# A change to a kernel

A Trainium2 kernel in raw Bass. Each change is traced through the code before it is run; then its result is given, and at the end why.

## The inputs

The reference program's inputs, by name, type and shape:

~~~text
L0_attn_x: float32 [8, 512, 128]
L0_ffn_weight: float32 [128, 128]
L1_attn_w_qkv: float32 [3072, 128]
L1_attn_w_out: float32 [128, 1024]
L1_attn_b_out: float32 [128]
L1_attn_ln_g: float32 [64]
L1_attn_ln_b: float32 [64]
L1_attn_w1: float32 [16, 64]
L1_attn_b1: float32 [16]
L1_attn_w2: float32 [1, 16]
L1_attn_b2: float32 [1]
L1_ffn_attn_norm_w: float32 [128]
L1_ffn_ffn_norm_w: float32 [128]
L1_ffn_wq: float32 [128, 128]
L1_ffn_wk: float32 [32, 128]
L1_ffn_wv: float32 [32, 128]
L1_ffn_wo: float32 [128, 128]
L1_ffn_gate_w: float32 [8, 128]
L1_ffn_expert_w: float32 [8, 128, 128]
~~~

## The kernel

This version passes the check below. Parts that the changes do not touch are left out, as marked.

~~~python
import concourse.bass as bass
from concourse import mybir
from contextlib import ExitStack
FP32 = mybir.dt.float32
BF16 = mybir.dt.bfloat16
ALU = mybir.AluOpType
ACT = mybir.ActivationFunctionType
AX = mybir.AxisListType
B, S, D = 8, 512, 128
R = 4
SEG = 64
TILES = B * R
CT = 8
CHUNKS = TILES // CT
DH, HEADS = 64, 16
PROJ = 16
TOP_K = 32
NSEL = 2 * TOP_K + 2
LOWEST = -3e38
# ... lines 20 to 32 left out
class Phase:
    def __init__(self, nc, ctx, tag=""):
        self.nc, self.ctx, self.tag, self.all_sems = nc, ctx, tag, []
    def sb(self, name, shape, dt=FP32):
        return self.ctx.enter_context(self.nc.sbuf_tensor(self.tag + name, shape, dt))
    def ps(self, name, shape, dt=FP32):
        return self.ctx.enter_context(self.nc.psum_tensor(self.tag + name, shape, dt))
    def sem(self, name):
        self.all_sems.append(self.nc.alloc_semaphore(name=self.tag + name))
        return self.all_sems[-1]
# ... lines 43 to 45 left out
    def sems(self, names):
        return {n: self.sem(n) for n in names.split()}
def dilated_and_ternary_phase(nc, top, dram):
    with ExitStack() as ctx:
        ph = Phase(nc, ctx, "a_")
        sm = ph.sems(
            "s1_std s1_ostd s1_orstd s2_std s2_ostd s3_std s3_qstd s1_stats s1_mv s1_rstd s1_norm s1_n s1_nT_psum s1_nT s1_scores s1_E s1_sum s1_O s1_ostats s1_omv "
            "s1_sq s1_var s1_onorm s1_y s1_x "
# ... lines 54 to 75 stand in the diff
        small = lambda name, *shape: [ph.sb(f"{name}{c}", [128, CT, *shape]) for c in chunks]
        st, mv = small("st", 6), small("mv", 2)
        rs, nb, den, std, tmp, sc = (small(name) for name in ("rs", "nb", "den", "std", "tmp", "sc"))
        w = ph.sb("w", [128, D])
# ... lines 80 to 84 left out
        scale = ph.sb("scale", [128, 1])
        lim = ph.sb("lim", [128, 2])
        PS = [ph.ps(f"PS{c}", [128, CT, D]) for c in chunks]
        partsT = PS[-1][:, 0:2, :].bitcast(BF16).rearrange("p a (b d) -> p (a b) d", b=2)[:, 0:3, :]
# ... lines 89 to 95 stand in the diff
                  ("lower", top.lower_f), ("mask", top.mask_f))
        with nc.Block() as block:
            @block.sync
            def _(sp):
# ... lines 100 to 110 stand in the diff
                    for t in range(CT):
                        last = nc.vector.bn_stats(st[c][:, t, :], src(t))
                    last.then_inc(sm[s + "stats"], 1)
                    dve.wait_ge(sm[s + "stats"], k)
# ... lines 115 to 125 left out
                def ternary_weights():
                    dve.wait_ge(sm["loaded_first"], 16 * len(FIRST))
                    nc.vector.tensor_copy(top.ident_bf[:, :], top.ident[:, :]).then_inc(sm["ident_bf"], 1)
# ... lines 129 to 142 left out
                    nc.vector.tensor_tensor(w[:, :], pos[:, :], low[:, :], ALU.subtract).then_inc(sm["tern_full"], 1)
# ... lines 144 to 146 left out
                    nc.vector.tensor_tensor(rest[:, :], w[:, :], part[:, 0, :], ALU.subtract).then_inc(sm["rest1"], 1)
# ... lines 148 to 152 left out
                def other_weights():
                    dve.wait_ge(sm["loaded"], 16 * len(OTHERS))
                    nc.vector.tensor_reduce(
                        top.w_qmeanT[:, :], top.w_qkvT[:, 0:HEADS * DH].rearrange("p (h d) -> p d h", h=HEADS),
                        AX.X, ALU.add).then_inc(sm["mean_w"], 1)
# ... lines 158 to 175 left out
                for c in chunks:
                    dve.wait_ge(sm["s1_nT_psum"], done[c])
                    nc.vector.tensor_copy(nT[c][:, :, :], PS[c][:, :, :]).then_inc(sm["s1_nT"], 1)
# ... lines 179 to 205 left out
                for c in chunks:
                    dve.wait_ge(sm["s2_nT_psum"], done[c])
                    nc.vector.tensor_copy(nT[c][:, :, :], PS[c][:, :, :]).then_inc(sm["s2_nT"], 1)
                for c in chunks:
# ... lines 210 to 218 left out
                    nc.vector.tensor_tensor(ratio[c][:, :, :], PS[c][:, :, :],
                                            den[c][:, :].rearrange("p (t o) -> p t o", o=1).broadcast_to([128, CT, D]),
                                            ALU.mult).then_inc(sm["s2_ratio"], 1)
                    dve.wait_ge(sm["s2_ratio"], done[c])
                    nc.vector.tensor_scalar(q[c][:, :, :], ratio[c][:, :, :], ROUND, ROUND,
                                            ALU.add, ALU.subtract).then_inc(sm["s2_q"], 1)
# ... lines 225 to 254 left out
                for c in chunks:
                    dve.wait_ge(sm["s3_nT_psum"], done[c])
                    nc.vector.tensor_copy(nT[c][:, :, :], PS[c][:, :, :]).then_inc(sm["s3_nT"], 1)
                for last_c, c in staggered:
                    if c is not None:
                        dve.wait_ge(sm["s3_qm"], done[c])
# ... lines 261 to 266 stand in the diff
                    for t in range(CT):
                        last = nc.scalar.activation(dst(t), src(t), ACT.Identity, bias=nb[c][:, t:t + 1],
                                                    scale=rs[c][:, t:t + 1])
                    return last
                def deviation(s, src, c, ready, eps=True):
                    act.wait_ge(sm[ready], done[c])
                    nc.scalar.activation(std[c][:, :], src(c), ACT.Sqrt,
                                         bias=top.eps[:, :] if eps else 0.0).then_inc(sm[s + "std"], 1)
                for c in chunks:
                    act.dma_start(X[c][:, :, :], dram["x"][:, CT * c:CT * c + CT, :]).then_inc(x_in[c], 16)
# ... lines 277 to 285 left out
                for c in chunks:
                    act.wait_ge(sm["zeroed"], done[c])
                    act.wait_ge(sm["s1_scores"], done[c])
                    for a in range(2):
                        seg = slice(SEG * a, SEG * a + SEG)
                        last = nc.scalar.activation(expS[c][seg, :, seg], PS[c][seg, :, seg], ACT.Exp,
                                                    scale=float(D) ** -0.5)
# ... lines 293 to 321 left out
                for last_c, c in staggered:
                    if c is not None:
                        deviation("s3_q", variance, c, "s3_qmv")
                    if last_c is not None:
                        act.wait_ge(sm["s3_qnorm"], done[last_c])
                        normalise(lambda t: z[last_c][:, t, :], lambda t: PS[last_c][:, t, 0:DH], last_c, done[last_c])\
                            .then_inc(sm["s3_z"], 1)
                for c in chunks:
# ... lines 330 to 352 stand in the diff
                    for c in chunks:
                        pool.wait_ge(sm[s + "_y"], done[c])
                        nc.gpsimd.tensor_tensor(X[c][:, :, :], X[c][:, :, :], y[c][:, :, :], ALU.add).then_inc(sm[s + "_x"], 1)
            @block.tensor
            def _(pe):
                def transposes(dst, src, ident, n=CT):
                    for t in range(n):
                        last = nc.tensor.transpose(dst(t), src(t), ident)
                    return last
                def mm(out, lhsT, rhs, start=True, stop=True):
                    return nc.tensor.matmul(out, lhsT, rhs, start=start, stop=stop)
# ... lines 364 to 405 left out
                for c in chunks:
# ... lines 407 to 409 left out
                    for t in range(CT):
                        last = mm(PS[c][:, t, 0:DH], nT[c][:, t, :], top.w_qmeanT[:, :])
                    last.then_inc(sm["s3_qm"], 1)
                for c in chunks:
                    pe.wait_ge(sm["s3_z"], done[c])
                    transposes(lambda t: PS[c][0:DH, t, :], lambda t: z[c][:, t, :], top.ident[:, :])\
# ... lines 416 to 435 stand in the diff
            "O_psum O_out Y_psum Y")
        NQ = TILES // 16
# ... lines 438 to 444 stand in the diff
        gate = ph.sb("gate", [128, R, B])
        rank = ph.sb("rank", [128, R, B])
        rank_rows = ph.sb("rank_rows", [B, S], BF16)
        SEL = ph.sb("SEL", [128, TILES, NSEL])
# ... lines 449 to 463 left out
        P0 = ph.ps("P0", [128, 4, 512])
        P1 = ph.ps("P1", [128, 4, 512])
        HALF = HEADS // 4
# ... lines 467 to 476 stand in the diff
                for Q in range(NQ):
# ... lines 478 to 484 stand in the diff
                        dve.wait_ge(sm["replaced"], t)
                    nc.vector.max(top8[:, :], src[:, :]).then_inc(sm["top8"], 1)
                    dve.wait_ge(sm["top8"], t + 1)
                    nc.vector.match_replace(SC[1 + t % 2][:, :], top8[:, :], src[:, :], LOWEST)\
                        .then_inc(sm["replaced"], 1)
                dve.wait_ge(sm["replaced"], TOP_K // 8)
# ... lines 491 to 499 stand in the diff
                dve.wait_ge(sm["gate_den"], 1)
                nc.vector.reciprocal(gate[:, :, :], gden[:, :, :]).then_inc(sm["gate"], 1)
                dve.wait_ge(sm["rank_psum"], 1)
# ... lines 503 to 509 stand in the diff
                dve.wait_ge(sm["rank"], 1)
                sel4 = SEL[:, :, :].rearrange("p (b r) j -> p b r j", b=B)
                rank4 = rank[:, :, :].rearrange("p r (b o) -> p b r o", o=1).broadcast_to([128, B, R, TOP_K + 1])
                gate4 = gate[:, :, :].rearrange("p r (b o) -> p b r o", o=1).broadcast_to([128, B, R, TOP_K])
                for b in range(B):
                    nc.vector.tensor_tensor(
                        sel4[:, b, :, TOP_K:2 * TOP_K + 1], rank4[:, b, :, :],
                        top.iota[:, 0:TOP_K + 1].rearrange("p (o j) -> p o j", o=1).broadcast_to([128, R, TOP_K + 1]),
                        ALU.is_equal).then_inc(sm["plain"], 1)
                dve.wait_ge(sm["gate"], 1)
                for b in range(B):
                    dve.wait_ge(sm["plain"], b + 1)
                    nc.vector.tensor_tensor(sel4[:, b, :, 0:TOP_K], sel4[:, b, :, TOP_K:2 * TOP_K],
                                            gate4[:, b, :, :], ALU.mult).then_inc(sm["sel"], 1)
                dve.wait_ge(sm["rank_rows_psum"], 1)
                nc.vector.tensor_copy(rank_rows[:, :], P1[0:B, 1, :]).then_inc(sm["rank_rows"], 1)
# ... lines 526 to 536 left out
                nc.vector.tensor_tensor(gv[:, :, :], G[:, :, TOP_K:2 * TOP_K], bcast(means[:, 1, :], TOP_K),
                                        ALU.subtract).then_inc(sm["gathered"], 1)
# ... lines 539 to 548 left out
                nc.vector.tensor_copy(ya[:, :], P0[0:B, 1, 0:D]).then_inc(sm["yu_copy"], 1)
                dve.wait_ge(sm["yu_copy"], 1)
                nc.vector.tensor_tensor(yu[:, :], ya[:, :], top.b_out[:, :], ALU.add).then_inc(sm["yu"], 1)
                nc.vector.tensor_tensor(dY[:, :], P0[0:B, 1, D:2 * D], ya[:, :], ALU.subtract).then_inc(sm["dy"], 1)
                for Q in range(NQ):
                    dve.wait_ge(sm["dots_psum"], Q + 1)
                    dots = (P0, P1)[Q][:, :, :].rearrange("p a (h k) -> p (a h) k", k=128)
# ... lines 556 to 559 left out
                for Q in range(NQ):
                    dve.wait_ge(sm["diag_d"], Q + 1)
                    dve.wait_ge(sm["diag_a"], Q + 1)
                    nc.vector.tensor_reduce(dmax[Q][:, :], diag[Q][:, :, :], AX.X, ALU.max).then_inc(sm["dmax"], 1)
# ... lines 564 to 566 left out
                    nc.vector.tensor_tensor(diag[Q][:, :, :], diag[Q][:, :, :], bcast(dmax[Q][:, :], TOP_K),
                                            ALU.subtract).then_inc(sm["centred"], 1)
                for Q in range(NQ):
                    dve.wait_ge(sm["probs"], Q + 1)
                    nc.vector.tensor_reduce(dsum[Q][:, :], diag[Q][:, :, :], AX.X, ALU.add).then_inc(sm["dsum"], 1)
# ... lines 572 to 578 left out
                    nc.vector.tensor_tensor(diag[Q][:, :, :], diag[Q][:, :, :], bcast(dsum[Q][:, :], TOP_K),
                                            ALU.mult).then_inc(sm["probs_n"], 1)
                    dve.wait_ge(sm["probs_n"], Q + 1)
                    dve.wait_ge(sm["zeroed"], 1 + NQ)
# ... lines 583 to 586 left out
                for Q in range(NQ):
                    dve.wait_ge(sm["O_psum"], Q + 1)
                    nc.vector.tensor_copy(OT[:, :, :], P0[:, 0:2, :].rearrange("p a (i t) -> p (a i) t", t=128))\
                        .then_inc(sm["O_out"], 1)
                    dve.wait_ge(sm["Y_psum"], Q + 1)
                    nc.vector.tensor_copy(top.Y[Q][:, :], P0[:, 2, 0:D])
# ... lines 593 to 600 stand in the diff
                for Q in range(NQ):
                    act.wait_ge(sm["dots_psum"], Q + 1)
                    dots = (P0, P1)[Q][:, :, :].rearrange("p a (h k) -> p (a h) k", k=128)
                    for j in range(2, 4):
                        rows = slice(32 * j, 32 * j + 32)
                        last = nc.scalar.activation(diag[Q][rows, :, :], dots[rows, :, rows], ACT.Copy)
                    last.then_inc(sm["diag_a"], 1)
                for Q in range(NQ):
                    act.wait_ge(sm["centred"], Q + 1)
                    nc.scalar.activation(em[Q][:, :], dmax[Q][:, :], ACT.Exp, scale=-float(DH) ** -0.5)
                    nc.scalar.activation(diag[Q][:, :, :], diag[Q][:, :, :], ACT.Exp, scale=float(DH) ** -0.5)\
                        .then_inc(sm["probs"], 1)
            @block.tensor
# ... lines 614 to 625 stand in the diff
                for r in range(1, R):
                    for r2 in range(r):
                        last = mm(P1[:, 0, r * B:r * B + B], top.ones_bf[:, :], mask_bf[:, r2, :], False,
                                  r == R - 1 and r2 == r - 1)
                last.then_inc(sm["rank_psum"], 1)
# ... lines 631 to 634 left out
                pe.wait_ge(sm["tok"], 1)
                pe.wait_ge(sm["zeroed"], 1)
# ... lines 637 to 672 left out
                for Q in range(NQ):
# ... lines 674 to 677 left out
                    dots = (P0, P1)[Q]
# ... lines 679 to 684 left out
                for Q in range(NQ):
# ... lines 686 to 699 left out
                    mm(P0[:, 2, D:2 * D], top.batch_rows[:, Q, :], yu[:, :]).then_inc(sm["Y_psum"], 1)
        ph.close()
def projection_phase(nc, top, dram):
    with ExitStack() as ctx:
        ph = Phase(nc, ctx, "c_")
        sm = ph.sems("rms_bias y_psum y_stats y_mv y_std y_rstd x shift x_stats x_mv std rstd norm a n4 aT_psum aT "
                     "q_psum k_psum v_psum q1 k1 qr kr q2 k2 q3 k3 v_ready zeroed")
        batches = range(B)
        two, three = range(2), range(3)
        stored = [ph.sem(f"stored{c}") for c in three]
# ... lines 710 to 724 left out
        X, N4 = top.X, top.N4
        TURNS = range(-1, B + 3)
        def wait(eng, sem, value):
            if value > 0:
                eng.wait_ge(sem, value)
        with nc.Block() as block:
            @block.sync
            def _(sp):
                for n in batches:
                    c = n % 3
                    for slot, times, qpart, kpart in PAIRS:
                        sp.wait_ge(sm["q3"], n + 1)
                        sp.wait_ge(sm["k3"], n + 1)
                        sp.dma_start(dram["q_store"](n, slot, times), Qp[c][:, qpart:qpart + times, :])\
                            .then_inc(stored[c], 16)
                        sp.dma_start(dram["k_store"](n, slot, times),
                                     Kp[c][:, kpart:kpart + 1, :].broadcast_to([KVD, times, S]))\
                            .then_inc(stored[c], 16)
                for c in three:
                    sp.wait_ge(stored[c], 96 * len(range(c, B, 3)))
            @block.gpsimd
            def _(pool):
                def normed(n):
                    pool.wait_ge(sm["norm"], n + 1)
                    for t in range(R):
                        last = nc.gpsimd.tensor_scalar(N4[:, R * n + t, :], X[:, R * n + t, :], x_mv[n][:, t, 0:1],
                                                       rs[n][:, 0, t:t + 1], ALU.subtract, ALU.mult)
                    last.then_inc(sm["n4"], 1)
                def third_parts(n):
                    pool.wait_ge(sm["k2"], n + 1)
                    nc.gpsimd.tensor_tensor(Kp[n % 3][:, 2, :], Kr[n % 2][:, :], Kp[n % 3][:, 1, :], ALU.subtract)\
                        .then_inc(sm["k3"], 1)
                    pool.wait_ge(sm["q2"], n + 1)
                    nc.gpsimd.tensor_tensor(Qp[n % 3][:, 2, :], Qr[n % 2][:, :], Qp[n % 3][:, 1, :], ALU.subtract)\
                        .then_inc(sm["q3"], 1)
                nc.gpsimd.memset(rms_bias[:, :], RMS_EPS * LN_EPS).then_inc(sm["rms_bias"], 1)
                nc.gpsimd.memset(top.V4[:, :, :, HD4:VW], 0.0).then_inc(sm["zeroed"], 1)
                pool.wait_ge(sm["zeroed"], 1)
                nc.gpsimd.memset(top.V4[:, :, :, HD4:HD4 + 1], 1.0).then_inc(sm["zeroed"], 1)
                for turn in TURNS:
                    if turn - 2 in batches:
                        third_parts(turn - 2)
                    if turn - 1 in batches:
                        normed(turn - 1)
            @block.vector
            def _(dve):
# ... lines 771 to 812 left out
                dve.wait_ge(sm["zeroed"], 2)
# ... lines 814 to 828 left out
            def _(act):
                def normalise(n):
                    act.wait_ge(sm["norm"], n + 1)
                    wait(act, sm["aT_psum"], n - 1)
                    for t in range(R):
                        last = nc.scalar.activation(a[n % 2][:, t, :], X[:, R * n + t, :], ACT.Identity,
                                                    bias=nb[n][:, t:t + 1], scale=rs[n][:, 1, t:t + 1])
# ... lines 836 to 840 left out
                def deviations_x(n):
                    act.wait_ge(sm["x_mv"], n + 1)
                    nc.scalar.activation(std[n][:, 0, :], x_mv[n][:, :, 1], ACT.Sqrt, bias=top.eps[:, :])
                    nc.scalar.activation(std[n][:, 1, :], x_mv[n][:, :, 1], ACT.Sqrt, scale=1.0 + RMS_EPS,
                                         bias=rms_bias[:, :]).then_inc(sm["std"], 1)
# ... lines 846 to 874 left out
            def _(pe):
                def mm(out, lhsT, rhs, start=True, stop=True):
                    return nc.tensor.matmul(out, lhsT, rhs, start=start, stop=stop)
                def attended(n):
                    wait(pe, sm["x"], n - 1)
                    rows = slice(TOP_K * (n % 4), TOP_K * (n % 4) + TOP_K)
                    for r in range(R):
                        mm(PY[n % 2][:, r, :], top.selT[n // 4][rows, 128 * r:128 * r + 128],
                           top.Y[n // 4][rows, :], True, False)
                        last = mm(PY[n % 2][:, r, :], top.first_row[rows, :], top.yU[n // 4][rows, :], False, True)
                    last.then_inc(sm["y_psum"], 1)
                def by_channel(n):
                    pe.wait_ge(sm["a"], n + 1)
                    wait(pe, sm["v_ready"], n - 1)
                    at = PT[n % 2][:, :].rearrange("c (p r) -> c r p", r=R)
                    for r in range(R):
                        last = nc.tensor.transpose(at[:, r, :], a[n % 2][:, r, :], top.ident[:, :])
                    last.then_inc(sm["aT_psum"], 1)
                def project(n):
                    pe.wait_ge(sm["aT"], n + 1)
                    wait(pe, sm["kr"], n - 1)
                    mm(PK[n % 2][0:KVD, :], top.wk4T[:, :], aT[n % 2][:, :]).then_inc(sm["k_psum"], 1)
                    wait(pe, sm["qr"], n - 1)
                    mm(PQ[n % 2][:, :], top.wq4T[:, :], aT[n % 2][:, :]).then_inc(sm["q_psum"], 1)
                    for t in range(R):
                        last = mm(PT[n % 2][:, KVD * t:KVD * t + KVD], aT[n % 2][:, 128 * t:128 * t + 128],
                                  top.wv4T[:, :])
                    last.then_inc(sm["v_psum"], 1)
                for turn in TURNS:
                    if turn + 1 in batches:
                        attended(turn + 1)
                    if turn - 1 in batches:
                        by_channel(turn - 1)
                        project(turn - 1)
        ph.close()
def causal_attention_phase(nc, top, dram):
    with ExitStack() as ctx:
        ph = Phase(nc, ctx, "d_")
        sm = ph.sems("mask_wide ones S S_max part1 rest1 part2 rest2 parts mT_psum mT ST P masked PV O_sb O_T O_raw rden O_tok")
        two = range(2)
        RING = 3
        SPLIT_AT = HEADS // 2 - LEAD
        ROWS_UNIT = 3 * SPLIT_AT + 2
        stacks = [[ph.sem(f"stacks{c}{a}") for a in two] for c in two]
# ... lines 919 to 926 left out
        P = [ph.sb(f"P{k}", [128, 2, PAIRW]) for k in range(4)]
# ... lines 928 to 966 left out
        with nc.Block() as block:
            @block.sync
            def _(sp):
                def load_stack(b, c, u):
                    for a in two:
                        sp.dma_start(Qs[c][half(a, ROWS), 4 * u:4 * u + 4, :], dram["q_load"](b, 8 * a + 4 * u, 4))\
                            .then_inc(stacks[c][u], 16)
                        sp.dma_start(Ks[c][half(a, ROWS), u:u + 1, :], dram["k_load"](b, 2 * a + u, 1))\
                            .then_inc(stacks[c][u], 16)
                def max_rows(n, m, c):
                    sp.wait_ge(sm["mT"], n + 1)
                    sp.dma_start(dram["m_store"](c), mT[c][:, :]).then_inc(rows_stored[c], 16)
                    sp.wait_ge(rows_stored[c], 16 * m + 16)
                    for a in two:
                        at = 64 * a + ROWS
                        sp.dma_start(Qs[c][at:at + 3, :, :], dram["m_load"](c, a))\
                            .then_inc(rows_in[c], 16)
                def step(n, m, c, more):
                    if more:
                        if n + 2 < B:
                            sp.wait_ge(sm["ST"], n * NT + NT // 2)
                            load_stack(n + 2, c, 0)
                        max_rows(n + 1, m if c == 0 else m + 1, 1 - c)
                        if n + 2 < B:
                            sp.wait_ge(sm["ST"], n * NT + NT)
                            load_stack(n + 2, c, 1)
                sp.wait_ge(sm["ones"], 2)
                for b in two:
                    for u in two:
                        load_stack(b, b, u)
                max_rows(0, 0, 0)
                steps(step)
            @block.gpsimd
            def _(pool):
                def divide(n, g):
                    pool.wait_ge(sm["rden"], (n * NG + g) // 2 + 1)
                    k = g // 2
                    out_ = top.O4[:, QT * n:QT * n + QT, :].rearrange("p q (a x) -> p (q a) x", a=2)
                    nc.gpsimd.tensor_tensor(
                        out_[:, :, 4 * HD4 * k:4 * HD4 * k + 4 * HD4].rearrange("p s (i d) -> p s i d", d=HD4),
                        Or[k][:, :, :, :, 0:HD4].rearrange("p q a i d -> p (q a) i d"),
                        rden[k][:, :, :, :].rearrange("p q a (i o) -> p (q a) i o", o=1)
                        .broadcast_to([128, 2 * QT, 4, HD4]), ALU.mult).then_inc(sm["O_tok"], 1)
                def step(n, m, c, more):
                    for pair in range(HEADS // 2):
                        for unit in range(3):
                            for b, g, _ in turns(n, pair, unit, 7):
                                if g % 2:
                                    divide(b, g)
                            pool.wait_ge(sm["P"], n * NT + 3 * pair + unit + 1)
                            for at in ((P_AT[0],), (P_AT[1],), P_AT[2:])[unit]:
                                view = P[pair % 4][:, :, at:at + 128]
                                last = nc.gpsimd.affine_select(out=view, in_=view, compare_op=ALU.is_ge, fill=0.0,
                                                               base=0, pattern=[[0, 2], [1, 128]],
                                                               channel_multiplier=-1)
                            last.then_inc(sm["masked"], 1)
                for c in two:
                    nc.gpsimd.memset(Ks[c][:, :, :], 1.0).then_inc(sm["ones"], 1)
                steps(step)
                for pair, unit in LAST_TURNS:
                    for b, g, _ in turns(B, pair, unit, 7):
                        if g % 2:
                            divide(b, g)
            @block.vector
            def _(dve):
                def maxima(n, c, some):
                    for k, f in some:
                        h, fill = ORDER[k], fill_of(k, f)
                        dve.wait_ge(sm["S"], n * NS + fill + 1)
                        src, out_ = pS[fill % RING], masked_S[fill % RING]
                        for q, at in ((3, 0),) if f == 0 else ((2, 0),) if f == 1 else ((1, 0), (0, 256)):
                            w = 128 * q + 128
                            last = nc.vector.tensor_tensor_reduce(
                                out=out_[:, at:at + w], in0=src[:, at:at + w], in1=wide_mask[:, 512 - w:512],
                                scale=1.0, scalar=LOWEST, op0=ALU.add, op1=ALU.max,
# ... lines 1042 to 1061 left out
                def step(n, m, c, more):
                    for pair in range(HEADS // 2):
                        if more and pair == SPLIT_AT:
                            split(n + 1, 1 - c)
                        for unit in range(3):
# ... lines 1067 to 1069 left out
                            if more:
                                for ahead, k, f in fills_of(n, pair, unit):
                                    b, _, b_c = others(n, m, c, ahead)
# ... lines 1073 to 1085 left out
            def _(act):
# ... lines 1087 to 1104 left out
                def step(n, m, c, more):
                    for pair in range(HEADS // 2):
                        for unit in range(3):
# ... lines 1108 to 1113 left out
                            nc.scalar.activation(P[pair % 4][:, :, P_AT[unit]:P_AT[unit] + w],
                                                 pT[(3 * pair + unit) % 2][:, :, 0:w], ACT.Exp,
                                                 scale=float(HD4) ** -0.5).then_inc(sm["P"], 1)
# ... lines 1117 to 1128 left out
            def _(pe):
                def mm(out, lhsT, rhs, start=True, stop=True):
                    return nc.tensor.matmul(out, lhsT, rhs, start=start, stop=stop)
# ... lines 1132 to 1202 left out
def experts_phase(nc, top, dram, out):
    with ExitStack() as ctx:
        ph = Phase(nc, ctx, "e_")
        sm = ph.sems("oT_psum oT proj h sq rms rrms hT_psum hT logits best index diff ediff wden w1 w2 picks pick1 "
                     "comb0 comb0b comb scale exp_psum scaled_d scaled_a halved summed total stats mv std rstd shift norm y out "
                     "stored")
        chunks = range(CHUNKS)
        two = range(2)
# ... lines 1211 to 1219 left out
        T = [ph.sb(f"T{k}", [128, NE, D]) for k in range(4)]
        PA = [ph.ps(f"PA{k}", [128, CT, D]) for k in two]
        PE_ = [ph.ps(f"PE{k}", [128, NE, D]) for k in two]
        X = [top.X[:, CT * c:CT * c + CT, :] for c in chunks]
# ... lines 1224 to 1235 left out
        with nc.Block() as block:
            @block.sync
            def _(sp):
                for c in chunks:
                    sp.wait_ge(sm["out"], c + 1)
                    sp.dma_start(out[:, CT * c:CT * c + CT, :], moe[c][:, :, :]).then_inc(sm["stored"], 16)
                sp.wait_ge(sm["stored"], 16 * CHUNKS)
            @block.gpsimd
            def _(pool):
                def finish(c):
                    pool.wait_ge(sm["y"], c + 1)
                    nc.gpsimd.tensor_tensor(moe[c][:, :, :], h[c][:, :, :], X[c][:, :, :], ALU.add)\
                        .then_inc(sm["out"], 1)
                for u in range(TILES):
                    pool.wait_ge(sm["scaled_a" if u % 2 else "scaled_d"], u // 2 + 1)
                    nc.gpsimd.tensor_tensor(T[u % 4][:, 0:NE // 2, :], T[u % 4][:, 0:NE // 2, :],
                                            T[u % 4][:, NE // 2:NE, :], ALU.add).then_inc(sm["halved"], 1)
                    if u > CT and u % CT == 7:
                        finish(u // CT - 1)
                finish(CHUNKS - 1)
            @block.vector
            def _(dve):
# ... lines 1258 to 1261 left out
                def choose(c):
# ... lines 1263 to 1266 left out
                    nc.vector.tensor_tensor(logit[c][:, :, :],
                                            PA[c % 2][:, 0, 0:CT * NE].rearrange("p (t e) -> p t e", e=NE),
                                            wide(rr[c][:, :], NE), ALU.mult).then_inc(sm["scale"], 1)
                    dve.wait_ge(sm["scale"], c + 1)
# ... lines 1271 to 1288 left out
                def weigh(c):
                    dve.wait_ge(sm["ediff"], c + 1)
                    nc.vector.tensor_scalar(w[c][:, 2, :], w[c][:, 1, :], 1.0, None, ALU.add).then_inc(sm["wden"], 1)
# ... lines 1292 to 1294 left out
                    nc.vector.tensor_tensor(w[c][:, 2, :], w[c][:, 3, :], rr[c][:, :], ALU.mult).then_inc(sm["w2"], 1)
                    dve.wait_ge(sm["w2"], c + 1)
                    nc.vector.tensor_tensor(w[c][:, 3, :], w[c][:, 2, :], w[c][:, 1, :], ALU.mult)
                    dve.wait_ge(sm["pick1"], c + 1)
                    nc.vector.tensor_tensor(pick[c][:, 0, :, :], pick[c][:, 0, :, :], wide(w[c][:, 2, :], NE),
                                            ALU.mult).then_inc(sm["comb0"], 1)
                    dve.wait_ge(sm["comb0"], c + 1)
                    nc.vector.tensor_tensor(pick[c][:, 1, :, :], pick[c][:, 1, :, :], wide(w[c][:, 3, :], NE),
                                            ALU.mult).then_inc(sm["comb0b"], 1)
                    dve.wait_ge(sm["comb0b"], c + 1)
                    nc.vector.tensor_tensor(comb[c][:, :, :], pick[c][:, 0, :, :], pick[c][:, 1, :, :],
                                            ALU.add).then_inc(sm["comb"], 1)
                    dve.wait_ge(sm["comb"], c + 1)
                def scale_tile(u):
# ... lines 1309 to 1311 left out
                    nc.vector.tensor_tensor(T[u % 4][:, :, :], PE_[0][:, :, :], wide(comb[u // CT][:, u % CT, :], D),
                                            ALU.mult).then_inc(sm["scaled_d"], 1)
                def sum_tile(u):
                    dve.wait_ge(sm["halved"], u + 1)
                    nc.vector.tensor_reduce(moe[u // CT][:, u % CT, :],
                                            T[u % 4][:, 0:NE // 2, :].rearrange("p e d -> p d e"),
                                            AX.X, ALU.add).then_inc(sm["summed"], 1)
# ... lines 1319 to 1357 left out
            def _(act):
# ... lines 1359 to 1377 left out
                def normalise(c):
                    act.wait_ge(sm["norm"], c + 1)
                    for t in range(CT):
                        last = nc.scalar.activation(h[c][:, t, :], h[c][:, t, :], ACT.Identity,
                                                    bias=std[c][:, t:t + 1], scale=rs[c][:, t:t + 1])
                    last.then_inc(sm["y"], 1)
                def exp_difference(c):
                    act.wait_ge(sm["diff"], c + 1)
                    nc.scalar.activation(w[c][:, 1, :], w[c][:, 0, :], ACT.Exp).then_inc(sm["ediff"], 1)
                for u in TURNS:
                    if 0 <= u < TILES and u % 2:
# ... lines 1389 to 1392 left out
                        for e in range(NE):
                            last = nc.scalar.activation(T[u % 4][:, e, :], PE_[1][:, e, :], ACT.Copy,
                                                        scale=comb[u // CT][:, u % CT, e:e + 1])
# ... lines 1396 to 1410 left out
            def _(pe):
                def mm(out_, lhsT, rhs, start=True, stop=True):
                    return nc.tensor.matmul(out_, lhsT, rhs, start=start, stop=stop)
                def attention_by_channel(c):
                    if c >= 2:
                        pe.wait_ge(sm["scale"], c - 1)
# ... lines 1417 to 1431 left out
                def gate(c):
# ... lines 1433 to 1454 left out
def sandwich(nc, dram, out):
    with ExitStack() as ctx:
        top = Phase(nc, ctx)
        top.X = top.sb("X", [128, TILES, D])
        top.N3 = top.sb("N3", [128, TILES, D])
        top.N4 = top.N3
        top.V4 = top.sb("V4", [128, TILES, KV4, VW])
        top.shift = top.sb("shift", [128, TILES])
        top.O4 = top.sb("O4", [128, TILES, D])
        top.ident = top.sb("ident", [128, 128])
        top.ident_bf = top.sb("ident_bf", [128, 128], BF16)
        top.eps = top.sb("eps", [128, 1])
        top.eps_rms = top.sb("eps_rms", [128, 1])
        top.hadamard = top.sb("hadamard", [128, D])
# ... lines 1469 to 1478 stand in the diff
        top.iota = top.sb("iota", [128, TOP_K + 1])
        top.iota_col = top.sb("iota_col", [128, 1])
        top.batch_rows = top.sb("batch_rows", [B, 2, 128])
        top.batch_rows_bf = top.sb("batch_rows_bf", [B, 2, 128], BF16)
        top.first_row = top.sb("first_row", [128, 128])
        top.lower_f = top.sb("lower_f", [128, 128])
        top.lower = top.sb("lower", [128, 128], BF16)
        top.ones_bf = top.sb("ones_bf", [128, 128], BF16)
        top.selT = [top.sb(f"selT{Q}", [128, S]) for Q in range(2)]
        top.Y = [top.sb(f"Y{Q}", [128, D]) for Q in range(2)]
        top.yU = [top.sb(f"yU{Q}", [128, D]) for Q in range(2)]
        top.qkv4T = top.sb("qkv4T", [128, D + 2 * KVD])
        top.wq4T, top.wk4T, top.wv4T = (top.qkv4T[:, 0:D], top.qkv4T[:, D:D + KVD], top.qkv4T[:, D + KVD:D + 2 * KVD])
        top.wo4T = top.sb("wo4T", [128, D])
        top.gate_expT = top.sb("gate_expT", [128, NE + NE * D])
        top.norm_w = top.sb("norm_w", [128, 2])
        top.mask_f = top.sb("mask_f", [128, 128])
        top.mask_bf = top.sb("mask_bf", [128, 128], BF16)
# ... lines 1497 to 1501 left out
def kernel(**inputs):
    import numpy as np
    import concourse.bacc as bacc
    from concourse.bass_utils import run_bass_kernel_spmd
    def hadamard(size):
        h = np.array([[1.0]], dtype=np.float64)
        while h.shape[0] < size:
            h = np.block([[h, h], [h, -h]])
# ... lines 1510 to 1525 stand in the diff
        "b_out": np.broadcast_to(a["L1_attn_b_out"], (B, D)),
        "qkv4T": np.concatenate([by_channel(a["L1_ffn_wq"]), by_channel(a["L1_ffn_wk"]), a["L1_ffn_wv"]]).T,
        "wo4T": a["L1_ffn_wo"].T,
        "gate_expT": np.concatenate([a["L1_ffn_gate_w"], a["L1_ffn_expert_w"].reshape(NE * D, D)]).T,
        "norm_w": np.stack([a["L1_ffn_attn_norm_w"], a["L1_ffn_ffn_norm_w"]], axis=1),
        "iota": np.tile(np.arange(TOP_K + 1, dtype=np.float32), (128, 1)),
        "iota_col": (np.arange(128) % TOP_K).astype(np.float32).reshape(128, 1),
        "batch_rows": (np.arange(B)[:, None] == np.arange(2 * 128)[None] // TOP_K).astype(np.float32).reshape(B, 2, 128),
        "first_row": np.repeat((np.arange(128) % TOP_K == 0).astype(np.float32)[:, None], 128, axis=1),
        "lower": np.triu(np.ones((128, 128), np.float32), 1),
        "mask": np.triu(np.full((128, 128), -1e30, np.float32), 1),
    }
    nc = bacc.Bacc("TRN2", target_bir_lowering=False, num_devices=1)
    dram, send = {}, {}
# ... lines 1540 to 1546 stand in the diff
    def stack_load(stack):
        return lambda b, head, n: stack[bass.ds(b, 1), :, :, head:head + n, :].rearrange("o j d h t -> (o j d) h t")
    def stack_store(stack):
        return lambda b, slot, n: stack[b, slot:slot + n].rearrange("j d h t -> (d h) j t")
    dram["q_load"], dram["k_load"] = stack_load(q_stack), stack_load(k_stack)
    dram["q_store"], dram["k_store"] = stack_store(q_stack), stack_store(k_stack)
    dram["m_store"] = lambda c: m_rows[c].rearrange("k a i t -> (k a i) t")
# ... lines 1554 to 1558 left out
~~~

## The check

Each version is built for the chip and then run in the instruction-level simulator with its race detector on. The run must end, and the outputs must be finite and agree with the reference within bounds. A version can fail by a data race, a semaphore race, a deadlock, NaN or inf, wrong values, a read of memory that it has not written, or a refusal by the build. The simulator fills memory that was never written with NaN and refuses most reads of bytes that still belong to an earlier tile.

## Change 1, to the kernel above

~~~diff
--- before.py
+++ after.py
@@ -54,22 +54,22 @@
             "s2_stats s2_mv s2_rstd s2_norm s2_n s2_nT_psum s2_nT s2_xh s2_absmax s2_scale s2_rscale s2_ratio s2_q "
             "s2_qT_psum s2_qT s2_O s2_ostats s2_omv s2_sq s2_var s2_ors s2_ors2 s2_onorm s2_y s2_x s2_rounded "
             "s3_stats s3_mv s3_rstd s3_norm s3_n s3_nT_psum s3_nT s3_qm s3_qstats s3_qmv s3_qrstd s3_qnorm s3_z "
-            "s3_zT_psum s3_H s3_pre s3_hidden s3_score_psum s3_score")
+            "s3_zT_psum s3_H s3_pre s3_hidden s3_weighed s3_sum s3_score H_ones")
         sm |= ph.sems("loaded_first loaded zeroed ident_bf tern_abs tern_scale tern_steps tern_low tern_full "
                       "part1 rest1 part2 parts parts_psum parts_out mean_w mean_w_out eps")
         chunks = range(CHUNKS)
         flat = lambda a: a.rearrange("p t d -> p (t d)")
         x_in = [ph.sem(f"x_in{c}") for c in chunks]
-        score_kept = ph.sem("score_kept")
         X = [top.X[:, CT * c:CT * c + CT, :] for c in chunks]
         n = [top.N3[:, CT * c:CT * c + CT, :] for c in chunks]
         nT = [ph.sb(f"nT{c}", [128, CT, D]) for c in chunks]
         y = nT
-        u = [flat(nT[c][0:PROJ, :, :]) for c in chunks]
+        u = [nT[c][:, 0, :].rearrange("p (t k) -> p t k", k=PROJ) for c in chunks]
+        weighed = [nT[c][:, 1, :].rearrange("p (t k) -> p t k", k=PROJ) for c in chunks]
+        dots = [nT[c][:, 2, 0:CT] for c in chunks]
         expS = [ph.sb(f"expS{c}", [128, CT, D]) for c in chunks]
         ratio = expS
-        HT = [flat(expS[c][0:DH, :, :]) for c in chunks]
-        score = [flat(expS[c][0:1, :, :]).rearrange("a (b p r) -> a b p r", b=2, r=R) for c in chunks]
+        HT = [ph.sb(f"HT{c}", [DH + 1, CT * D]) for c in chunks]
         q = [ph.sb(f"q{c}", [128, CT, D], BF16) for c in chunks]
         qT = [ph.sb(f"qT{c}", [128, CT, D], BF16) for c in chunks]
         z = [ph.sb(f"z{c}", [128, CT, DH]) for c in chunks]
@@ -89,7 +89,7 @@
         done = [c + 1 for c in chunks]
         staggered = list(zip([None, *chunks], [*chunks, None]))
         FIRST = (("ident", top.ident), ("ffn_weight", w), ("hadamard", top.hadamard))
-        OTHERS = (("w_qkvT", top.w_qkvT), ("ln_gb", top.ln_gb), ("w1T", top.w1T), ("b1", top.b1), ("w2T", top.w2T),
+        OTHERS = (("w_qkvT", top.w_qkvT), ("ln_gb", top.ln_gb), ("w1T", top.w1T), ("w2", top.w2),
                   ("b2", top.b2), ("w_outT", top.w_outT), ("qkv4T", top.qkv4T), ("wo4T", top.wo4T),
                   ("gate_expT", top.gate_expT), ("norm_w", top.norm_w), ("b_out", top.b_out), ("iota", top.iota),
                   ("iota_col", top.iota_col), ("batch_rows", top.batch_rows), ("first_row", top.first_row),
@@ -100,11 +100,6 @@
                 for loads, sem in ((FIRST, "loaded_first"), (OTHERS, "loaded")):
                     for name, dst in loads:
                         sp.dma_start(dst[:], dram[name]).then_inc(sm[sem], 16)
-                for c in chunks:
-                    sp.wait_ge(sm["s3_score"], done[c])
-                    sp.dma_start(dram["scores"][:, 2 * S * c:2 * S * c + 2 * S],
-                                 score[c][:, :, :, :].rearrange("a b p r -> a (b p r)")).then_inc(score_kept, 16)
-                sp.wait_ge(score_kept, 16 * CHUNKS)
             @block.vector
             def _(dve):
                 def stats(src, c, k, s, width=D):
@@ -261,6 +256,16 @@
                         stats(lambda t: PS[c][:, t, 0:DH], c, done[c], "s3_q")
                     if last_c is not None:
                         norm_scalars(last_c, done[last_c], "s3_q")
+                for c in chunks:
+                    dve.wait_ge(sm["s3_hidden"], done[c])
+                    nc.vector.tensor_tensor(
+                        weighed[c], u[c], top.w2[:, :].rearrange("p (o k) -> p o k", o=1).broadcast_to([128, CT, PROJ]),
+                        ALU.mult).then_inc(sm["s3_weighed"], 1)
+                    dve.wait_ge(sm["s3_weighed"], done[c])
+                    nc.vector.tensor_reduce(dots[c], weighed[c], AX.X, ALU.add).then_inc(sm["s3_sum"], 1)
+                    dve.wait_ge(sm["s3_sum"], done[c])
+                    nc.vector.tensor_scalar(top.score[:, CT * c:CT * c + CT], dots[c], top.b2[:, :], None, ALU.add)\
+                        .then_inc(sm["s3_score"], 1)
             @block.scalar
             def _(act):
                 def normalise(dst, src, c, k):
@@ -330,23 +335,22 @@
                     if c == 0:
                         act.wait_ge(sm["loaded"], 16 * len(OTHERS))
                     act.wait_ge(sm["s3_zT_psum"], done[c])
-                    nc.scalar.activation(HT[c][:, :], PS[c][0:DH, :, :].rearrange("p t d -> p (t d)"),
+                    nc.scalar.activation(HT[c][0:DH, :], PS[c][0:DH, :, :].rearrange("p t d -> p (t d)"),
                                          ACT.Identity, bias=top.ln_gb[:, 1:2], scale=top.ln_gb[:, 0:1])\
                         .then_inc(sm["s3_H"], 1)
                 for c in chunks:
                     act.wait_ge(sm["s3_pre"], done[c])
-                    nc.scalar.activation(u[c][:, :], PS[c][0:PROJ, :, :].rearrange("p t d -> p (t d)"), ACT.Gelu,
-                                         bias=top.b1[:, :]).then_inc(sm["s3_hidden"], 1)
-                for c in chunks:
-                    act.wait_ge(sm["s3_score_psum"], done[c])
-                    nc.scalar.activation(score[c][:, :, :, :],
-                                         PS[c][0:1, :, :].rearrange("a (b r) p -> a b p r", b=2),
-                                         ACT.Identity, bias=top.b2[:, :]).then_inc(sm["s3_score"], 1)
+                    nc.scalar.activation(u[c], PS[c][:, 0, :].rearrange("p (t k) -> p t k", k=PROJ), ACT.Gelu)\
+                        .then_inc(sm["s3_hidden"], 1)
             @block.gpsimd
             def _(pool):
                 nc.gpsimd.memset(top.eps_rms[:, :], RMS_EPS)
                 nc.gpsimd.memset(top.eps[:, :], LN_EPS).then_inc(sm["eps"], 1)
-                nc.gpsimd.memset(top.ones_bf[:, :], 1.0)
+                nc.gpsimd.memset(top.ones_bf[:, :], 1.0).then_inc(sm["H_ones"], 1)
+                for c in chunks:
+                    pool.wait_ge(sm["H_ones"], done[c])
+                    nc.gpsimd.memset(HT[c][DH:DH + 1, :], 1.0).then_inc(sm["H_ones"], 1)
+                pool.wait_ge(sm["H_ones"], CHUNKS + 1)
                 for c in chunks:
                     nc.gpsimd.memset(expS[c][:, :, :], 0.0).then_inc(sm["zeroed"], 1)
                 for s in ("s1", "s2"):
@@ -416,20 +420,16 @@
                         .then_inc(sm["s3_zT_psum"], 1)
                 for c in chunks:
                     pe.wait_ge(sm["s3_H"], done[c])
-                    for a in range(2):
-                        last = mm(PS[c][0:PROJ, 4 * a:4 * a + 4, :], top.w1T[:, :], HT[c][:, S * a:S * a + S])
+                    pe.wait_ge(sm["H_ones"], done[c] + 1)
+                    for t in range(CT):
+                        last = mm(PS[c][:, 0, PROJ * t:PROJ * t + PROJ], HT[c][:, D * t:D * t + D], top.w1T[:, :])
                     last.then_inc(sm["s3_pre"], 1)
-                for c in chunks:
-                    pe.wait_ge(sm["s3_hidden"], done[c])
-                    for a in range(2):
-                        last = mm(PS[c][0:1, 4 * a:4 * a + 4, :], top.w2T[:, :], u[c][:, S * a:S * a + S])
-                    last.then_inc(sm["s3_score_psum"], 1)
         ph.close()
 def gated_attention_phase(nc, top, dram):
     with ExitStack() as ctx:
         ph = Phase(nc, ctx, "b_")
         sm = ph.sems(
-            "scores_in top8 replaced mask_row zeroed tok_psum tok mask_bf exp_gate gate_den gate rank_psum rank_sub "
+            "scores_psum scores_row top8 replaced mask_row zeroed tok_psum tok mask_bf exp_gate gate_den gate rank_psum rank_sub "
             "rank rank_rows_psum rank_rows rank_wide selT plain sel gather_psum nonsel bars gathered "
             "qk_psum qk_out qk_out_a v_psum v_out c_psum c_out yuc_psum yu_copy yu dy "
             "dots_psum diag_d diag_a dmax dmax0 centred probs em dsum den rden probs_n blocks "
@@ -438,7 +438,7 @@
         SC = [ph.sb(f"SC{j}", [B, S]) for j in range(3)]
         top8 = ph.sb("top8", [B, 8])
         mask_row = ph.sb("mask_row", [B, S])
-        tok = ph.sb("tok", [128, 2, R, B])
+        tok = ph.sb("tok", [128, R, B])
         mask_bf = ph.sb("mask_bf", [128, R, B], BF16)
         egate = ph.sb("egate", [128, R, B])
         gden = ph.sb("gden", [128, R, B])
@@ -467,10 +467,6 @@
         place = lambda h: h % 2 * (HEADS // 2) + h // 2
         bcast = lambda a, n: a.rearrange("p (t o) -> p t o", o=1).broadcast_to([128, a.shape[1], n])
         with nc.Block() as block:
-            @block.sync
-            def _(sp):
-                sp.dma_start(SC[0][:, :], dram["scores"].rearrange("a (b s) -> (a b) s", b=B))\
-                    .then_inc(sm["scores_in"], 16)
             @block.gpsimd
             def _(pool):
                 nc.gpsimd.memset(SEL[:, :, NSEL - 1:NSEL], 1.0).then_inc(sm["zeroed"], 1)
@@ -478,7 +474,9 @@
                     nc.gpsimd.memset(PT[Q][:, :, :], 0.0).then_inc(sm["zeroed"], 1)
             @block.vector
             def _(dve):
-                dve.wait_ge(sm["scores_in"], 16)
+                dve.wait_ge(sm["scores_psum"], 1)
+                nc.vector.tensor_copy(SC[0][:, :], P1[0:B, 0, :]).then_inc(sm["scores_row"], 1)
+                dve.wait_ge(sm["scores_row"], 1)
                 for t in range(TOP_K // 8):
                     src = SC[0] if t == 0 else SC[1 + (t - 1) % 2]
                     if t:
@@ -491,9 +489,9 @@
                 nc.vector.tensor_tensor(mask_row[:, :], SC[0][:, :], SC[1 + (TOP_K // 8 - 1) % 2][:, :],
                                         ALU.not_equal).then_inc(sm["mask_row"], 1)
                 dve.wait_ge(sm["tok_psum"], 1)
-                nc.vector.tensor_copy(mask_bf[:, :, :], P0[:, 0, R * B:2 * R * B].rearrange("p (r b) -> p r b", r=R))\
+                nc.vector.tensor_copy(mask_bf[:, :, :], P0[:, 0, 0:R * B].rearrange("p (r b) -> p r b", r=R))\
                     .then_inc(sm["mask_bf"], 1)
-                nc.vector.tensor_copy(tok[:, :, :, :], P0[:, 0, 0:2 * R * B].rearrange("p (k r b) -> p k r b", k=2, r=R))\
+                nc.vector.tensor_copy(tok[:, :, :], P0[:, 0, 0:R * B].rearrange("p (r b) -> p r b", r=R))\
                     .then_inc(sm["tok"], 1)
                 dve.wait_ge(sm["exp_gate"], 1)
                 nc.vector.tensor_scalar(gden[:, :, :], egate[:, :, :], 1.0, None, ALU.add).then_inc(sm["gate_den"], 1)
@@ -503,7 +501,7 @@
                 dve.wait_ge(sm["tok"], 1)
                 nc.vector.scalar_tensor_tensor(
                     out=rank[:, :, :], in0=P1[:, 0, 0:R * B].rearrange("p (r b) -> p r b", r=R), scalar=float(TOP_K),
-                    in1=tok[:, 1, :, :], op0=ALU.subtract, op1=ALU.mult).then_inc(sm["rank_sub"], 1)
+                    in1=tok[:, :, :], op0=ALU.subtract, op1=ALU.mult).then_inc(sm["rank_sub"], 1)
                 dve.wait_ge(sm["rank_sub"], 1)
                 nc.vector.tensor_scalar(rank[:, :, :], rank[:, :, :], float(TOP_K), None, ALU.add)\
                     .then_inc(sm["rank"], 1)
@@ -593,8 +591,8 @@
                     nc.vector.tensor_copy(top.yU[Q][:, :], P0[:, 2, D:2 * D]).then_inc(sm["Y"], 1)
             @block.scalar
             def _(act):
-                act.wait_ge(sm["tok"], 1)
-                nc.scalar.activation(egate[:, :, :], tok[:, 0, :, :], ACT.Exp, scale=-1.0).then_inc(sm["exp_gate"], 1)
+                nc.scalar.activation(egate[:, :, :], top.score[:, :].rearrange("p (b r) -> p r b", r=R), ACT.Exp,
+                                     scale=-1.0).then_inc(sm["exp_gate"], 1)
                 act.wait_ge(sm["qk_psum"], 2)
                 nc.scalar.activation(QK[:, HALF:, :, :], P0[:, :, :].rearrange("p i (k t) -> p i k t", k=2), ACT.Copy)\
                     .then_inc(sm["qk_out_a"], 1)
@@ -614,12 +612,15 @@
             def _(pe):
                 def mm(out, lhsT, rhs, start=True, stop=True):
                     return nc.tensor.matmul(out, lhsT, rhs, start=start, stop=stop)
+                by_row = P1[0:B, 0, :].rearrange("b (p r) -> b r p", r=R)
+                score = top.score[:, :].rearrange("p (b r) -> p r b", r=R)
+                for r in range(R):
+                    last = nc.tensor.transpose(by_row[:, r, :], score[:, r, :], top.ident[:, :])
+                last.then_inc(sm["scores_psum"], 1)
                 pe.wait_ge(sm["mask_row"], 1)
-                for k, src in enumerate((SC[0], mask_row)):
-                    by_r = src[:, :].rearrange("b (p r) -> b r p", r=R)
-                    for r in range(R):
-                        o = (k * R + r) * B
-                        last = nc.tensor.transpose(P0[:, 0, o:o + B], by_r[:, r, :], top.ident[0:B, 0:B])
+                by_r = mask_row[:, :].rearrange("b (p r) -> b r p", r=R)
+                for r in range(R):
+                    last = nc.tensor.transpose(P0[:, 0, r * B:r * B + B], by_r[:, r, :], top.ident[0:B, 0:B])
                 last.then_inc(sm["tok_psum"], 1)
                 pe.wait_ge(sm["mask_bf"], 1)
                 mm(P1[:, 0, 0:R * B], top.lower[:, :], mask_bf[:, :, :], True, False)
@@ -1469,10 +1470,10 @@
         top.ternT = top.sb("ternT", [128, 3, D], BF16)
         top.w_qmeanT = top.sb("w_qmeanT", [128, DH])
         top.ln_gb = top.sb("ln_gb", [DH, 2])
-        top.w1T = top.sb("w1T", [DH, PROJ])
-        top.b1 = top.sb("b1", [PROJ, 1])
-        top.w2T = top.sb("w2T", [PROJ, 1])
-        top.b2 = top.sb("b2", [1, 1])
+        top.w1T = top.sb("w1T", [DH + 1, PROJ])
+        top.w2 = top.sb("w2", [128, PROJ])
+        top.b2 = top.sb("b2", [128, 1])
+        top.score = top.sb("score", [128, TILES])
         top.w_qkvT = top.sb("w_qkvT", [128, 3 * HEADS * DH])
         top.w_outT = top.sb("w_outT", [128, HEADS // 2, D])
         top.b_out = top.sb("b_out", [B, D])
@@ -1510,16 +1511,14 @@
         return (h / np.sqrt(size)).astype(np.float32)
     a = {k: np.asarray(v) for k, v in inputs.items()}
     by_channel = lambda w: w.reshape(-1, HD4, D).transpose(1, 0, 2).reshape(-1, D)
-    col = lambda v: np.ascontiguousarray(v.reshape(-1, 1))
     arrays = {
         "x": a["L0_attn_x"].reshape(B, 128, R, D).transpose(1, 0, 2, 3).reshape(128, TILES, D),
         "ffn_weight": a["L0_ffn_weight"],
         "w_qkvT": a["L1_attn_w_qkv"].T,
         "ln_gb": np.stack([a["L1_attn_ln_g"], a["L1_attn_ln_b"]], axis=1),
-        "w1T": a["L1_attn_w1"].T,
-        "b1": col(a["L1_attn_b1"]),
-        "w2T": a["L1_attn_w2"].T,
-        "b2": col(a["L1_attn_b2"]),
+        "w1T": np.concatenate([a["L1_attn_w1"].T, a["L1_attn_b1"].reshape(1, PROJ)]),
+        "w2": np.broadcast_to(a["L1_attn_w2"].reshape(1, PROJ), (128, PROJ)),
+        "b2": np.broadcast_to(a["L1_attn_b2"].reshape(1, 1), (128, 1)),
         "ident": np.eye(128, dtype=np.float32),
         "hadamard": hadamard(D),
         "w_outT": a["L1_attn_w_out"].T.reshape(HEADS // 2, 128, D).transpose(1, 0, 2),
@@ -1540,7 +1539,6 @@
     for name, v in arrays.items():
         send[f"in_{name}_dram"] = np.ascontiguousarray(v)
         dram[name] = nc.dram_tensor(f"in_{name}_dram", v.shape, mybir.dt.from_np(v.dtype), kind="ExternalInput").ap()
-    dram["scores"] = nc.dram_tensor("scores", (1, B * S), FP32, kind="Internal").ap()
     q_stack = nc.dram_tensor("q_stack", (B, SLOTS, HD4, HEADS, S), BF16, kind="Internal").ap()
     k_stack = nc.dram_tensor("k_stack", (B, SLOTS, HD4, KV4, S), BF16, kind="Internal").ap()
     m_rows = nc.dram_tensor("m_rows", (2, 3, 2, HEADS // 2, S), BF16, kind="Internal").ap()
~~~

### Trace

1. Hunks in order.
- Phase a semaphores: `s3_score_psum` and `score_kept` go. `s3_weighed`, `s3_sum` and `H_ones` arrive.
- `u`, `weighed` and `dots` become views of `nT[c]` slots 0, 1 and 2. `HT` becomes four own tensors [65, 1024]; `score` goes.
- `OTHERS`: `b1` and `w2T` go, `w2` arrives.
- SP: the score stores go.
- DVE: a product, a sum and a bias add write `top.score`.
- ACT: `HT[c][0:DH, :]`, a Gelu on `PS[c][:, 0, :]`; the score activation goes.
- Pool: `ones_bf` increments, and row 64 of each HT is set to 1.
- PE: eight small matmuls per chunk; the second layer goes.
- Phase b: `scores_psum` and `scores_row` replace the DRAM load, `tok` loses a dimension, mask columns move to 0:32 of P0 bank 0, and `egate` reads `top.score`.
- Top and host: shapes of `w1T`, `w2`, `b2`, new `top.score`; `col` and `dram["scores"]` go.

2. `H_ones` counts. `memset(top.ones_bf...)` gives 1. For c=0 Pool waits 1 and its memset gives 2; c=1 waits 2 and gives 3; c=3 waits 4 and gives 5. Then `pool.wait_ge(sm["H_ones"], CHUNKS + 1)` waits 5. PE waits `done[c] + 1`: 2 for c=0, 3 for c=1, 5 for c=3. Could another increment meet PE's value 2? No: each memset is issued only after the previous one's count, so each value belongs to one instruction.

3. HT rows. ACT writes partitions 0:64, Pool writes partition 64 alone. These bytes are disjoint. The start at 64 is a quadrant boundary. PE reads all 65 rows after `s3_H` and `H_ones`. So the ones row has a writer, and the ACT rows too; nothing unwritten is read there.

4. First layer by hand. HT column 128t+p holds token p of tile t, since the input is `PS[c][0:DH, :, :]` flattened as `(t d)`. `mm(PS[c][:, 0, PROJ*t:...], HT[c][:, D*t:D*t+D], w1T)` has lhsT [65,128], rhs [65,16], and out [128,16]. For t=0 columns 0:16, t=3 columns 48:64, t=7 columns 112:128; slot 0 is filled exactly. All eight lie in one bank with start=True. Does a later `first_mm` spoil an earlier result? The Trainium skill on PSUM says it clears bits over the bank, not data, and no group here accumulates afterwards. The values stay. Row 64 of `w1T` is `b1`, multiplied by 1, so the bias is included before Gelu.

5. PS reuse. The out now covers partitions 64:128 of slot 0, which held the s3_qm means. Their readers are DVE `stats` and ACT `normalise`. ACT's `s3_z` for c follows `s3_qnorm`, which follows the statistics, and PE waits `s3_z` before transposing z and then `s3_H`. Both readers are behind. Four PS tensors of 4096 bytes take two banks each, so PE on chunk c+1 and ACT's Gelu on chunk c touch different banks.

6. nT reuse. The last PE read of `nT[c]` is the s3_qm matmul. ACT writes `u[c]` after `s3_pre`, whose matmuls come later on PE; the Trainium skill's page on TensorE says matmuls complete in program order. Moreover `s3_z` depends on `s3_qm`. DVE writes slots 1 and 2 after `s3_hidden`, hence after the same event. Pool's reads of `y` (= nT) belong to s1 and s2, and feed X that s3 starts from. Slots 0, 1 and 2 are distinct, so no in-place overlap either.

7. DVE tail. `weighed[c]` [128,8,16] from `u[c]` and `w2` broadcast to the same shape; all in SBUF at partition 0. `s3_weighed` is waited before the reduction, and `s3_sum` before the add. The Trainium skill's page on VectorE warns that its DRAIN does not make a same-engine read safe, and these waits supply that order. Is `w2` or `b2` loaded? `s3_hidden` follows `s3_pre`, `s3_H` and ACT's `act.wait_ge(sm["loaded"], 16 * len(OTHERS))`, so both have landed on every schedule. `len(OTHERS)` follows the tuple. Does the tail block an engine others need? ACT reaches `s3_hidden` using only earlier DVE signals, so there is no cycle.

8. Removed blocks. `s3_score_psum` and `score_kept` have lost both sides. `s3_score` is incremented with no waiter; it goes 1 to 4. `top.score` is then read by PE and ACT in phase b without a semaphore. What orders it is the end of the `nc.Block` and the close of the phase, whose body is left out. The printed phases b and c lean on the same border: `top.Y[Q]` is copied in b and read by PE in `attended` with no wait on the copy. The construct is thus the ordering for `top.Y[Q]` as for `top.score`.

9. Phase b score rows. `score[:, r, :]` is [128,8], columns b*4+r. The out `by_row[:, r, :]` is [8,128], stride 4. For r=0 columns 0,4,...,508; r=3 columns 3,7,...,511; all 512 of P1 bank 0 are written. The identity is 128×128 for 128 input partitions. Token p*R+r sits in tile b*R+r, by the host's reshape of x, so SC[0][b, p*4+r] has the old order. The output is 4 bytes per element, so the warning on narrow transposes does not apply.

10. DVE waits `scores_psum`, copies, waits `scores_row`, then starts `max`. PE next writes P1 bank 0 at the rank matmul, behind `mask_bf`, which DVE signals long after that copy completed. That rank matmul starts with start=True, so old score bits do not enter its sum.

11. Mask columns. PE writes r*8 to r*8+8 for r=0..3, 32 columns of P0 bank 0; both copies read 0:32. `mask_bf` and `tok` receive [128,4,8]; the rank step takes `tok[:, :, :]` as in1, shape equal to P1's view. It was the mask half before (index 1), so the meaning holds. PE waits `mask_bf` and then `tok` before going on.

12. Gate. `egate` [128,R,B] takes `top.score` as p r b; exp of −score, plus 1, reciprocal: the same sigmoid in the same order. Concurrent PE and ACT reads of one SBUF tensor conflict with nothing. The strided view is one partition dim and two free dims.

13. Space. HT adds 4×4096 = 16 KiB per partition in phase a. Visible phase a: nT 16, expS 16, q 8, qT 8, z 8, HT 16, about 72 KiB. Visible top: X, N3, O4 48, w_qkvT 12, w_outT 4, selT 4, and roughly 30 for V4 and the rest, near 98. That gives about 170 of 208 KiB; lines 80 to 84 are left out, so the total cannot be closed. Top itself grows by under 0.3 KiB, which also reaches phase d, whose total is unseen.

14. Semaphores of phase a number about a hundred, under the 256 on the core, of which some are reserved. `col` has no remaining use in the printed arrays. Host shapes: w1T (65,16), w2 (128,16), b2 (128,1) match their tensors.

15. Numerics. Bias in the matmul and a DVE dot change the rounding of scores by last bits. A top-32 boundary could flip only on a near tie. Selection, mask and gate all use the one `top.score`, moved as fp32.

16. Weighing. No fault was reached. The riskiest new access is the cross-phase read of `top.score`, closed by the end of `with nc.Block() as block`; within phase a it is the HT ones row, closed by `pe.wait_ge(sm["H_ones"], done[c] + 1)`. The remaining doubt is unseen space and a rank near-tie. The forecast is a pass.

Verdict before the run: it passes the check (chance of passing: 86 in 100).

### Result

The version passed the check. It also gave the right result on a Trainium2 chip.

## Why change 1 passed

A near version failed with a data race:

~~~text
RaceCondition: Serialization hazard (Pool instruction with Q7 core 4 writing SBUF partitions 64-79 then Pool instruction with Q7 core 0 writing SBUF partitions 64-79): the earlier instruction is Pool instruction #7 and engine Pool is only synchronized with Pool instructions through #4 when the current instruction issues; two Q7 cores both reading, or both writing, the same 16 SBUF partitions at the same time can corrupt data and hang the Pool engine (seen on trn2 hardware). Make the Pool engine wait for the earlier instruction's completion before it issues the current one.
Earlier instruction:
[cut]
~~~

From that version to this one:

~~~diff
--- before.py
+++ after.py
@@ -347,7 +347,9 @@
                 nc.gpsimd.memset(top.eps_rms[:, :], RMS_EPS)
                 nc.gpsimd.memset(top.eps[:, :], LN_EPS).then_inc(sm["eps"], 1)
-                nc.gpsimd.memset(top.ones_bf[:, :], 1.0)
-                for c in chunks:
+                nc.gpsimd.memset(top.ones_bf[:, :], 1.0).then_inc(sm["H_ones"], 1)
+                for c in chunks:
+                    pool.wait_ge(sm["H_ones"], done[c])
                     nc.gpsimd.memset(HT[c][DH:DH + 1, :], 1.0).then_inc(sm["H_ones"], 1)
+                pool.wait_ge(sm["H_ones"], CHUNKS + 1)
                 for c in chunks:
                     nc.gpsimd.memset(expS[c][:, :, :], 0.0).then_inc(sm["zeroed"], 1)
@@ -419,5 +421,5 @@
                 for c in chunks:
                     pe.wait_ge(sm["s3_H"], done[c])
-                    pe.wait_ge(sm["H_ones"], done[c])
+                    pe.wait_ge(sm["H_ones"], done[c] + 1)
                     for t in range(CT):
                         last = mm(PS[c][:, 0, PROJ * t:PROJ * t + PROJ], HT[c][:, D * t:D * t + D], top.w1T[:, :])
~~~

The riskiest place is the row of ones, `memset(HT[c][DH:DH + 1, :], 1.0)`. It writes partition 64 only, and Pool's cores are counted from the operand's start partition, so core 0 serves it. The memset of `top.ones_bf`, on 128 partitions from 0, has core 4 on partitions 64-79.

The near version had no Pool wait between them. Its message names core 4 writing 64-79, then core 0 writing 64-79. The pair is likely `ones_bf` and the first HT memset; the cut text does not name it.

Here `ones_bf` increments `H_ones`, and `pool.wait_ge(sm["H_ones"], done[c])` waits for 1 before the first HT memset. `pool.wait_ge(sm["H_ones"], CHUNKS + 1)` waits for 5 before the `expS` memsets, where core 4 would follow core 0. That reverse pair alone was not run.

The extra increment moves PE's threshold to `done[c] + 1`, 2 to 5, so chunk c still waits for its own row. The deciding rule comes from the message; the Trainium skill's GPSIMD page adds that consecutive Pool instructions are no barrier between cores. Before the change the printed opening memsets all covered 128 partitions from 0, so each core kept its own partitions.

The trace in hindsight. The forecast was right. Step 2 decided most: it counted the Pool waits 1 to 4 and 5 and PE's 2 to 5 correctly, but used them only to show which increment meets each wait. Step 3 compared Pool with ACT and noted the start at 64, yet never asked which Q7 core writes partition 64 beside the neighbouring full memsets. Step 16 credited PE's wait for the HT row, not the Pool waits. So the hazard of the near version was never named, though its guard was traced. Steps 8 and 13 rested on left-out lines: the close of the phase and the space total. The pass settles both for the build and simulator; the chip's right result also answers step 15's near-tie doubt for the inputs run.

To carry over. When a Pool instruction starting at a partition other than 0 is added beside Pool instructions starting at 0, work out which Q7 core touches each group of 16 partitions, and look for a Pool wait on completion both before and after it wherever the cores differ.
